# A change to a kernel

A Trainium2 kernel in Tile for eight cores. Each change is traced through the code before it is run; then its result is given, and at the end why.

## The inputs

From the reference program:

~~~python
kernel_name = 'mk_flamingo_gated_d1_seqx_r4_9f9e9b'
~~~

The reference program's inputs, by name, type and shape, before any split over the cores:

~~~text
x: bfloat16 [4, 1024, 256]
ctx_1024: bfloat16 [4, 154, 256]
g_xattn: bfloat16 [1]
g_ffn: bfloat16 [1]
L0_xattn_Wq: bfloat16 [256, 256]
L0_xattn_bq: bfloat16 [256]
L0_xattn_Wk: bfloat16 [256, 256]
L0_xattn_bk: bfloat16 [256]
L0_xattn_Wv: bfloat16 [256, 256]
L0_xattn_bv: bfloat16 [256]
L0_xattn_Wo: bfloat16 [256, 256]
L0_xattn_bo: bfloat16 [256]
L0_ffn_W1: bfloat16 [256, 1024]
L0_ffn_b1: bfloat16 [1024]
L0_ffn_A1: bfloat16 [3, 256, 8]
L0_ffn_B1: bfloat16 [3, 8, 1024]
L0_ffn_R1: bfloat16 [256, 3]
L0_ffn_W2: bfloat16 [1024, 256]
L0_ffn_b2: bfloat16 [256]
L0_ffn_A2: bfloat16 [3, 1024, 8]
L0_ffn_B2: bfloat16 [3, 8, 256]
L0_ffn_R2: bfloat16 [1024, 3]
~~~

## The kernel

This version passes the check below. Lines that stand in the diff are not repeated here, as marked.

~~~python
import numpy as np
import ml_dtypes
from concourse import bass, mybir
from concourse.libnrt import PhysicalAddress, logical_to_physical_core_id
from concourse.kernels.custom_comms.operand import get_peer_info
BF = mybir.dt.bfloat16
F32 = mybir.dt.float32
ACTF = mybir.ActivationFunctionType
ALU = mybir.AluOpType
AX = mybir.AxisListType
D = 256
T = 512
NT = 4
H = 16
HD = 16
HV = HD + 1
S = 154
S0 = 128
SR = S - S0
FF = 1024
NX = 3
RK = 8
MR = 32
NZ = NX * RK
# ... lines 25 to 31 stand in the diff
        "ctx_1024": (("core_a", "core_b"), None, None),
    }
def _tables():
    half = HD // 2
    base = (np.arange(0, HD, 2, dtype=np.float64) + 0.4 * HD) / (1.4 * HD)
    inv = 1.0 / 10000.0 ** (np.arange(half, dtype=np.float64) / half)
    def tab(pos, down, mul):
        sc = base[:, None] ** (pos[None, :] / 256.0)
        if down:
            sc = 1.0 / sc
        ang = inv[:, None] * pos[None, :]
        c = np.repeat(np.cos(ang) * sc * mul, 2, axis=0)
        s = np.repeat(np.sin(ang) * sc * mul, 2, axis=0)
        return np.stack([np.tile(c, (8, 1)), np.tile(s, (8, 1))], axis=1)
    tok = (np.arange(128)[None, :] * NT + np.arange(NT)[:, None]).reshape(-1)
    q = np.stack([tab(tok + hb * T, False, HD**-0.5) for hb in range(2)])
    k = tab(np.arange(S), True, 1.0)
    ident = np.eye(128)
    rot = np.zeros((128, 128))
    for i in range(64):
        rot[2 * i + 1, 2 * i] = -1.0
        rot[2 * i, 2 * i + 1] = 1.0
    mask = (np.arange(128)[:, None] // HD == np.arange(8)[None, :]).astype(np.float64)
    b = lambda a: np.ascontiguousarray(a).astype(ml_dtypes.bfloat16)
    return b(q.reshape(2, 128, 2 * T)), b(np.concatenate([ident, rot, mask, k.reshape(128, 2 * S)], axis=1))
def kernel(tc, ins, outs):
    nc = tc.nc
    out = outs[0]
    qtab_np, const_np = _tables()
    qtab_d = nc.inline_tensor(qtab_np, name="qtab_c")
    const_d = nc.inline_tensor(const_np, name="const_c")
# ... lines 63 to 72 stand in the diff
        eps = wp.tile([128, 1], F32, name="eps")
        nc.vector.memset(eps[:], 1e-5)
        x_sb = wp.tile([128, NT, D], BF, name="x_sb")
        xv = ins["x"][0].rearrange("(p j) d -> p j d", j=NT)
        wn = {}
        def load_w(n):
            wn[n] = wp.tile([128, 2, D], BF, name="n" + n)
            nc.sync.dma_start(out=wn[n][:], in_=ins["L0_xattn_" + n].rearrange("(c p) e -> p c e", p=128))
        const = wp.tile([128, 264 + 2 * S], BF, name="const")
        ctx0 = wp.tile([128, D], BF, name="ctx0")
        ctx1 = wp.tile([128, D], BF, name="ctx1")
        nc.vector.memset(ctx1[:], 0.0)
        bqk = wp.tile([128, 4], BF, name="bqk")
        bv = wp.tile([128, 2], BF, name="bv")
        bo = wp.tile([128, D], BF, name="bo")
        g = wp.tile([128, 2], BF, name="g")
        qtab = wp.tile([128, 2, T], BF, name="qtab")
        w1 = wp.tile([128, 2, FF], BF, name="w1")
        w2 = wp.tile([128, 8, NW], BF, name="w2")
        a1t = wp.tile([128, NX, 2, RK], BF, name="a1t")
        r1t = wp.tile([128, 2, NX], BF, name="r1t")
        a2t = wp.tile([128, NX, 8, RK], BF, name="a2t")
        r2t = wp.tile([128, 8, NX], BF, name="r2t")
        b1a = wp.tile([128, FF], BF, name="b1a")
        b2a = wp.tile([128, D], BF, name="b2a")
        kr = wp.tile([128, H, 32], BF, name="kr")
        vaug = wp.tile([128, H, HV], BF, name="vaug")
        vrem = wp.tile([128, 4, 4, HV], BF, name="vrem")
        zg = [wp.tile([128, NT, 128], BF, name=f"zg{k}") for k in range(2)]
        with nc.allow_non_contiguous_dma(reason="small bias columns"):
            nc.gpsimd.dma_start(out=bqk[:, 0:2], in_=ins["L0_xattn_bq"].rearrange("(c p) -> p c", p=128))
            nc.gpsimd.dma_start(out=bqk[:, 2:4], in_=ins["L0_xattn_bk"].rearrange("(c p) -> p c", p=128))
        nc.gpsimd.memset(kr[:], 0.0)
        nc.gpsimd.memset(b1a[:], 0.0)
        nc.gpsimd.memset(b2a[:], 0.0)
# ... lines 108 to 122 stand in the diff
            load_w("Wo")
            nc.sync.dma_start(out=bv[:], in_=ins["L0_xattn_bv"].rearrange("(c p) -> p c", p=128))
            nc.sync.dma_start(out=bo[:], in_=ins["L0_xattn_bo"][:].partition_broadcast(128))
            nc.sync.dma_start(out=g[:, 0:1], in_=ins["g_xattn"][:].partition_broadcast(128))
            nc.sync.dma_start(out=g[:, 1:2], in_=ins["g_ffn"][:].partition_broadcast(128))
            nc.sync.dma_start(out=w1[:], in_=ins["L0_ffn_W1"].rearrange("(p c) h -> p c h", c=2))
            nc.sync.dma_start(out=a1t[:], in_=ins["L0_ffn_A1"].rearrange("e (p c) r -> p e c r", c=2))
            nc.sync.dma_start(out=r1t[:], in_=ins["L0_ffn_R1"].rearrange("(p c) e -> p c e", c=2))
            nc.sync.dma_start(out=b1a[0:NZ, :], in_=ins["L0_ffn_B1"].rearrange("e r h -> (e r) h"))
            nc.sync.dma_start(out=b1a[NZ : NZ + 1, :], in_=ins["L0_ffn_b1"][None, :])
            nc.sync.dma_start(out=w2[:, :, 0:D], in_=ins["L0_ffn_W2"].rearrange("(p c) o -> p c o", c=8))
            nc.sync.dma_start(out=a2t[:], in_=ins["L0_ffn_A2"].rearrange("e (p c) r -> p e c r", c=8))
            nc.sync.dma_start(out=r2t[:], in_=ins["L0_ffn_R2"].rearrange("(p c) e -> p c e", c=8))
            nc.sync.dma_start(out=b2a[0:NZ, :], in_=ins["L0_ffn_B2"].rearrange("e r h -> (e r) h"))
            nc.sync.dma_start(out=b2a[NZ : NZ + 1, :], in_=ins["L0_ffn_b2"][None, :])
        ident = const[:, 0:128]
# ... lines 139 to 145 stand in the diff
        nc.gpsimd.memset(vrem[:], 0.0)
        for i in range(4):
# ... lines 148 to 348 stand in the diff
        x1 = wp.tile([128, NT, D], BF, name="x1")
        x1T = wp.tile([128, 2, T], BF, name="x1T")
        rs2 = wp.tile([128, NT, 2], F32, name="rs2")
# ... lines 352 to 382 stand in the diff
                else:
# ... lines 384 to 450 stand in the diff
            recv = cc.sems[k]
            for arm in tc.SwitchCoreId([mybir.EngineType.Pool, mybir.EngineType.SP], n=256):
                rank = arm.logical % 8
                if rank == 0:
                    if k == 0:
                        cc.wait_entry_barrier(synchronizes=[])
                    total = 0
                    me = arm.logical
                    for r in range(1, 8):
                        src = PhysicalAddress.from_phys(
                            logical_to_physical_core_id(me + r, arm.node_id_4, trn_type="TRN2"), node_id=arm.pa.node_id
                        )
                        total += bin(get_peer_info(src, arm.pa).peer_dma_mask & mask_bits).count("1")
                    cc.wait_inc(recv, total, acquire=[every[k][:]])
                    nc.sync.dma_start(out=ov[:, 0, j0:j1, :], in_=mine[:, j0:j1, :])
                    nc.sync.dma_start(out=ov[:, 1:8, j0:j1, :], in_=every[k][:])
                else:
                    dst = PhysicalAddress.from_phys(
                        logical_to_physical_core_id(arm.logical - rank, arm.node_id_4, trn_type="TRN2"),
                        node_id=arm.pa.node_id,
                    )
                    to = get_peer_info(arm.pa, dst)
                    cc.remote_dma(
                        every[k][:, rank - 1], mine[:, j0:j1, :], remote_sem=recv,
                        pid=to.peer_pid, routing_id=to.peer_routing_id, dma_engine_mask=to.peer_dma_mask & mask_bits,
# ... lines 476 to 494 stand in the diff
~~~

## The check

Each version is built for the chip and then run in the instruction-level simulator with its race detector on. The run must end, and the outputs must be finite and agree with the reference within bounds. A version can fail by a data race, a semaphore race, a deadlock, NaN or inf, wrong values, a read of memory that it has not written, or a refusal by the build. The simulator fills memory that was never written with NaN and refuses most reads of bytes that still belong to an earlier tile. Tile gives a tile its slot at its first write; tiles of one tag take their slots in the order in which the code first writes them, while other ready work may be reordered; a deadlock over slots is found when the kernel is built.

## Change 1, to the kernel above

~~~diff
--- before.py
+++ after.py
@@ -25,7 +25,13 @@
 NW = D + NZ + NX
 QGROUPS = ((0, 1), (1, 2), (2, 4))
 PIECES = ((0, 2), (2, 3), (3, 4))
-SBLOCKS = tuple(range(4 * i, 4 * i + 4) for i in range(5))
+SC_AT = (
+    (7.3, 7.7, 8.75, 9.1, 9.45),
+    (11.1, 11.6, 12.1, 12.6, 13.1),
+    (15.0, 15.6, 16.2, 16.8, 17.4),
+    (18.2, 18.8, 19.4, 20.0, 20.6),
+)
+POST_AT = (10.9, 14.0, 18.2, 21.6)
 def input_shard_spec():
     return {
         "x": (("core_a", "core_b"), "hbm", None),
@@ -63,10 +69,7 @@
     with (
         tc.sbuf_pool(name="w", bufs=1) as wp,
         tc.sbuf_pool(name="tmp", bufs=3) as tp,
-        tc.psum_pool(name="sc", bufs=3) as bp,
-        tc.psum_pool(name="z", bufs=1) as zp,
-        tc.psum_pool(name="acc", bufs=2) as ap,
-        tc.psum_pool(name="ps", bufs=2) as pp,
+        tc.psum_pool(name="ps", bufs=8) as pp,
     ):
         warm = wp.tile([128, 256], BF, name="warm")
         nc.vector.memset(warm[:], 0.0)
@@ -108,15 +111,14 @@
         nc.sync.dma_start(out=x_sb[:, 0:2, :], in_=xv[:, 0:2, :])
         nc.sync.dma_start(out=const[:], in_=const_d[:, :])
         load_w("Wq")
+        load_w("Wk")
         nc.sync.dma_start(out=ctx0[:], in_=ins["ctx_1024"][0, 0:S0, :])
         nc.sync.dma_start(out=ctx1[:SR, :], in_=ins["ctx_1024"][0, S0:S, :])
-        load_w("Wk")
         pid = nc.scalar.partition_id()
-        nc.scalar.dma_start(
-            out=qtab[:],
-            in_=qtab_d[bass.ds(pid % 2, 1)].rearrange("o p (a t) -> p (o a) t", a=2),
-        )
+        qsrc = qtab_d[bass.ds(pid % 2, 1)].rearrange("o p (a t) -> p (o a) t", a=2)
+        nc.scalar.dma_start(out=qtab[:, :, 0:256], in_=qsrc[:, :, 0:256])
         nc.scalar.preload_act_table_set("natural_log_exp_and_others")
+        nc.scalar.dma_start(out=qtab[:, :, 256:512], in_=qsrc[:, :, 256:512])
         with nc.allow_non_contiguous_dma(reason="small weights"):
             load_w("Wv")
             nc.sync.dma_start(out=x_sb[:, 2:4, :], in_=xv[:, 2:4, :])
@@ -139,7 +141,7 @@
         rotm = const[:, 128:256]
         mask8 = const[:, 256:264]
         ktab = const[:, 264:].rearrange("p (a s) -> p a s", a=2)
-        ps = ap.tile([128, 256], F32, name="acc")
+        ps = pp.tile([128, 256], F32, name="ps")
         for i in range(13):
             nc.tensor.matmul(ps[:], warm[:, 0:128], warm[:], start=True, stop=True)
         nc.gpsimd.memset(vaug[:], 1.0)
@@ -148,201 +150,213 @@
             nc.gpsimd.memset(vrem[32 * i : 32 * i + SR, :, i, HD:], 1.0)
         maskm = wp.tile([128, 8, S0], BF, name="maskm")
         nc.gpsimd.tensor_copy(maskm[:], mask8.unsqueeze(2).to_broadcast([128, 8, S0]))
-        def stats(src, tag, n):
+        steps = []
+        def step(t, fn, *args):
+            steps.append((t, len(steps), fn, args))
+        tl = {}
+        def copy_act(dst, src):
+            nc.scalar.copy(dst, src)
+        def copy_dve(dst, src):
+            nc.vector.tensor_copy(dst, src)
+        xn = wp.tile([128, NT, D], BF, name="xn")
+        xnT = wp.tile([128, 2, T], BF, name="xnT")
+        qx = wp.tile([128, 2, T], BF, name="qx")
+        def bn(src, tag, n):
             st = tp.tile([128, n, 6], F32, name="st" + tag)
             mv = tp.tile([128, n, 2], F32, name="mv" + tag)
-            lv = tp.tile([128, n], F32, name="lv" + tag)
             for j in range(n):
                 nc.vector.bn_stats(st[:, j, :], src[:, j, :])
                 nc.vector.bn_aggr(mv[:, j, :], st[:, j, :])
+            return mv
+        def logvar(mv, tag, n):
+            lv = tp.tile([128, n], F32, name="lv" + tag)
             nc.scalar.activation(lv[:], mv[:, :, 1], ACTF.Ln, bias=eps[:])
-            return mv, lv
-        def layernorm(src, dst, j0, j1):
+            return lv
+        def ln_stats(j0, j1):
+            tl["mv", j0] = bn(x_sb[:, j0:j1, :], "1", j1 - j0)
+        def ln_rstd(j0, j1):
+            lv = logvar(tl["mv", j0], "1", j1 - j0)
+            rs = tl["rs", j0] = tp.tile([128, j1 - j0], F32, name="rs")
+            nc.scalar.activation(rs[:], lv[:], ACTF.Exp, scale=-0.5)
+        def ln_apply(j0, j1):
+            mv, rs = tl["mv", j0], tl["rs", j0]
+            for j in range(j1 - j0):
+                nc.vector.tensor_scalar(
+                    xn[:, j0 + j, :], x_sb[:, j0 + j, :], mv[:, j, 0:1], rs[:, j : j + 1], ALU.subtract, ALU.mult
+                )
+        def tr_tokens(key, src, strided, j0, j1):
             n = j1 - j0
-            mv, lv = stats(src[:, j0:j1, :], "1", n)
-            rs = tp.tile([128, n], F32, name="rs")
-            nc.scalar.activation(rs[:], lv[:], ACTF.Exp, scale=-0.5)
-            for j in range(n):
-                nc.vector.tensor_scalar(
-                    dst[:, j0 + j, :], src[:, j0 + j, :], mv[:, j, 0:1], rs[:, j : j + 1], ALU.subtract, ALU.mult
-                )
-        def transpose_tokens(src, dst, strided, j0, j1, copy):
-            n = j1 - j0
-            ps = pp.tile([128, 2, n, 128], BF, name="ps")
+            ps = tl[key] = pp.tile([128, 2, n, 128], BF, name="ps")
             for c in range(2):
                 for j in range(n):
                     cols = src[:, j0 + j, c::2] if strided else src[:, j0 + j, c * 128 : (c + 1) * 128]
                     nc.tensor.transpose(ps[:, c, j, :], cols, ident)
-            copy(dst[:, :, j0 * 128 : j1 * 128], ps[:].rearrange("p c j t -> p c (j t)"))
-        xn = wp.tile([128, NT, D], BF, name="xn")
-        xnT = wp.tile([128, 2, T], BF, name="xnT")
-        qx = wp.tile([128, 2, T], BF, name="qx")
-        wqkT = {}
-        def transpose_qk(n, copies):
-            w = wp.tile([128, 2, 2, 256], BF, name=n + "T")
-            for c in range(2):
-                ps = bp.tile([128, 2, 256], F32, name="sc")
+        def tr_copy(key, dst, j0, j1, copy):
+            copy(dst[:, :, j0 * 128 : j1 * 128], tl[key][:].rearrange("p c j t -> p c (j t)"))
+        wqkT = {n: wp.tile([128, 2, 2, 256], BF, name=n + "T") for n in ("Wq", "Wk")}
+        wvT = wp.tile([128, 2, D], BF, name="wvT")
+        woT = wp.tile([128, 2, D], BF, name="woT")
+        def tr_qk(n, c):
+            ps = tl[n, c] = pp.tile([128, 2, 256], F32, name="ps")
+            for fc in range(2):
+                nc.tensor.matmul(ps[:, fc, :], wn[n][:, fc, c::2], const[:, 0:256], start=True, stop=True)
+        def tr_vo(n):
+            ps = tl[n] = pp.tile([128, 2, D], F32, name="ps")
+            for c in range(2):
                 for fc in range(2):
-                    nc.tensor.matmul(ps[:, fc, :], wn[n][:, fc, c::2], const[:, 0:256], start=True, stop=True)
-                copies[c](w[:, c], ps[:])
-            wqkT[n] = w
-        def qproj(j0, j1, act=(), eng=None):
+                    src = wn[n][:, fc, c::2] if n == "Wv" else wn[n][:, fc, c * 128 : (c + 1) * 128]
+                    nc.tensor.matmul(ps[:, c, fc * 128 : (fc + 1) * 128], src, ident, start=True, stop=True)
+        bcol = wp.tile([128, 2, 4], F32, name="bcol")
+        def bias_cols():
+            ps = tl["bcol"] = pp.tile([128, 2, 4], F32, name="ps")
+            nc.tensor.matmul(ps[:, 0, :], ident, bqk[:], start=True, stop=True)
+            nc.tensor.matmul(ps[:, 1, :], rotm, bqk[:], start=True, stop=True)
+        def q_mm(j0, j1, fc):
             c0, c1 = j0 * 128, j1 * 128
-            n = c1 - c0
-            qt = tp.tile([128, 2, 2, n], BF, name="qt")
-            for fc in range(2):
-                ps = pp.tile([128, 2, n], F32, name="ps")
+            ps = tl["q", j0, fc] = pp.tile([128, 2, c1 - c0], F32, name="ps")
+            for r in range(2):
+                for c in range(2):
+                    nc.tensor.matmul(
+                        ps[:, r, :], wqkT["Wq"][:, c, fc, r * 128 : (r + 1) * 128], xnT[:, c, c0:c1],
+                        start=(c == 0), stop=(c == 1),
+                    )
+        def q_bias_act(j0, j1, fc):
+            qt = tl["qt", j0, fc] = tp.tile([128, 2, (j1 - j0) * 128], BF, name="qt")
+            for r in range(2):
+                nc.scalar.activation(qt[:, r, :], tl["q", j0, fc][:, r, :], ACTF.Identity, bias=bcol[:, r, fc : fc + 1])
+        def q_rope(j0, j1, fc, dve):
+            c0, c1 = j0 * 128, j1 * 128
+            if dve:
+                qt = tp.tile([128, 2, c1 - c0], BF, name="qt")
                 for r in range(2):
-                    for c in range(2):
-                        nc.tensor.matmul(
-                            ps[:, r, :], wqkT["Wq"][:, c, fc, r * 128 : (r + 1) * 128], xnT[:, c, c0:c1],
-                            start=(c == 0), stop=(c == 1),
-                        )
-                for r in range(2):
-                    if fc in act:
-                        nc.scalar.activation(qt[:, fc, r, :], ps[:, r, :], ACTF.Identity, bias=bcol[:, r, fc : fc + 1])
-                    else:
-                        nc.vector.scalar_tensor_tensor(
-                            qt[:, fc, r, :], ps[:, r, :], bcol[:, r, fc : fc + 1], qtab[:, r, c0:c1], ALU.add, ALU.mult
-                        )
-                if fc in act:
-                    nc.vector.tensor_tensor(qt[:, fc], qt[:, fc], qtab[:, :, c0:c1], ALU.mult)
-                (eng or nc.vector).tensor_tensor(qx[:, fc, c0:c1], qt[:, fc, 0, :], qt[:, fc, 1, :], ALU.add)
-        layernorm(x_sb, xn, *QGROUPS[0])
-        transpose_qk("Wq", (nc.scalar.copy, nc.scalar.copy))
-        transpose_tokens(xn, xnT, True, *QGROUPS[0], nc.vector.tensor_copy)
-        bcol = wp.tile([128, 2, 4], F32, name="bcol")
+                    nc.vector.scalar_tensor_tensor(
+                        qt[:, r, :], tl["q", j0, fc][:, r, :], bcol[:, r, fc : fc + 1], qtab[:, r, c0:c1], ALU.add, ALU.mult
+                    )
+            else:
+                qt = tl["qt", j0, fc]
+                nc.vector.tensor_tensor(qt[:], qt[:], qtab[:, :, c0:c1], ALU.mult)
+            nc.vector.tensor_tensor(qx[:, fc, c0:c1], qt[:, 0, :], qt[:, 1, :], ALU.add)
         cT = wp.tile([128, 2, 2, 128], BF, name="cT")
-        ps = pp.tile([128, 2, 2, 128], BF, name="ps")
-        for c in range(2):
-            nc.tensor.transpose(ps[:, c, 0, :], ctx0[:, c::2], ident)
-            nc.tensor.transpose(ps[:, c, 1, :], ctx1[:, c::2], ident)
-        nc.vector.tensor_copy(cT[:, :, 0, :], ps[:, :, 0, :])
-        nc.vector.tensor_copy(
-            cT[:, :, 1, :].rearrange("p c (i s) -> p c i s", i=4),
-            ps[:, :, 1, 0:32].unsqueeze(2).to_broadcast([128, 2, 4, 32]),
-        )
-        transpose_qk("Wk", (nc.vector.tensor_copy, nc.scalar.copy))
-        ps = ap.tile([128, 2, 4], F32, name="acc")
-        nc.tensor.matmul(ps[:, 0, :], ident, bqk[:], start=True, stop=True)
-        nc.tensor.matmul(ps[:, 1, :], rotm, bqk[:], start=True, stop=True)
-        nc.vector.tensor_copy(bcol[:], ps[:])
         cTf = cT[:].rearrange("p c a s -> p c (a s)")
         kt = wp.tile([128, 2, 2, S], BF, name="kt")
         kx = wp.tile([128, 2, S], BF, name="kx")
         kblk = wp.tile([128, H, S0], BF, name="kblk")
-        def kproj(fc):
-            ps = bp.tile([128, 2, S], F32, name="sc")
+        def ctx_tr():
+            ps = tl["ctx"] = pp.tile([128, 2, 2, 128], BF, name="ps")
+            for c in range(2):
+                nc.tensor.transpose(ps[:, c, 0, :], ctx0[:, c::2], ident)
+                nc.tensor.transpose(ps[:, c, 1, :], ctx1[:, c::2], ident)
+        def ctx_copy():
+            ps = tl["ctx"]
+            nc.vector.tensor_copy(cT[:, :, 0, :], ps[:, :, 0, :])
+            nc.vector.tensor_copy(
+                cT[:, :, 1, :].rearrange("p c (i s) -> p c i s", i=4),
+                ps[:, :, 1, 0:32].unsqueeze(2).to_broadcast([128, 2, 4, 32]),
+            )
+        def k_mm(fc):
+            ps = tl["k", fc] = pp.tile([128, 2, S], F32, name="ps")
             for r in range(2):
                 for c in range(2):
                     nc.tensor.matmul(
                         ps[:, r, :], wqkT["Wk"][:, c, fc, r * 128 : (r + 1) * 128], cTf[:, c, 0:S],
                         start=(c == 0), stop=(c == 1),
                     )
+        def k_bias(fc):
             for r in range(2):
-                nc.scalar.activation(kt[:, fc, r, :], ps[:, r, :], ACTF.Identity, bias=bcol[:, r, 2 + fc : 3 + fc])
+                nc.scalar.activation(
+                    kt[:, fc, r, :], tl["k", fc][:, r, :], ACTF.Identity, bias=bcol[:, r, 2 + fc : 3 + fc]
+                )
+        def k_rope(fc):
             nc.vector.tensor_tensor(kt[:, fc], kt[:, fc], ktab, ALU.mult)
             nc.vector.tensor_tensor(kx[:, fc, :], kt[:, fc, 0, :], kt[:, fc, 1, :], ALU.add)
-        def kmask(fc, i):
+        def k_mask(fc, i):
             nc.vector.tensor_tensor(
                 kblk[:, fc * 8 + i * 4 : fc * 8 + i * 4 + 4, :],
                 kx[:, fc, 0:S0].unsqueeze(1).to_broadcast([128, 4, S0]), maskm[:, i * 4 : i * 4 + 4, :], ALU.mult,
             )
-        P = [[None] * 20 for _ in range(NT)]
-        def scores_exp(j):
-            c0, c1 = j * 128, j * 128 + 128
-            for rng in SBLOCKS:
-                ps = bp.tile([128, len(rng), 128], F32, name="sc")
-                p = tp.tile([128, len(rng), 128], BF, name="p", bufs=15)
-                for k, b in enumerate(rng):
-                    if b < H:
-                        lhs, fc = kblk[:, b, :], b // 8
-                    else:
-                        i = b - H
-                        lhs, fc = kr[:, 4 * i : 4 * i + 4, :].rearrange("p h s -> p (h s)"), i // 2
-                    nc.tensor.matmul(ps[:, k, :], lhs, qx[:, fc, c0:c1], start=True, stop=True)
-                    P[j][b] = p[:, k, :]
-                nc.scalar.activation(p[:], ps[:], ACTF.Exp)
-                yield
-        def prep(j0, j1, act, eng):
-            layernorm(x_sb, xn, j0, j1)
-            transpose_tokens(xn, xnT, True, j0, j1, nc.vector.tensor_copy)
-            qproj(j0, j1, act, eng)
-        sc = scores_exp(0)
-        kproj(0)
-        qproj(*QGROUPS[0], (1,))
-        kmask(0, 0)
-        kproj(1)
-        next(sc)
-        kmask(0, 1)
-        next(sc)
-        kmask(1, 0)
-        next(sc)
-        kmask(1, 1)
-        nc.vector.tensor_tensor(
-            kr[:].rearrange("p (c h) s -> p c h s", c=2)[:, :, :, 0:SR],
-            kx[:, :, S0:].unsqueeze(2).to_broadcast([128, 2, 8, SR]),
-            maskm[:, :, 0:SR].unsqueeze(1).to_broadcast([128, 2, 8, SR]),
-            ALU.mult,
-        )
-        next(sc)
-        next(sc)
-        prep(*QGROUPS[1], (), nc.vector)
-        wvT = wp.tile([128, 2, D], BF, name="wvT")
-        woT = wp.tile([128, 2, D], BF, name="woT")
+        def k_rem():
+            nc.vector.tensor_tensor(
+                kr[:].rearrange("p (c h) s -> p c h s", c=2)[:, :, :, 0:SR],
+                kx[:, :, S0:].unsqueeze(2).to_broadcast([128, 2, 8, SR]),
+                maskm[:, :, 0:SR].unsqueeze(1).to_broadcast([128, 2, 8, SR]),
+                ALU.mult,
+            )
         v1 = wp.tile([128, D], BF, name="v1")
-        def transpose_vo(n, w, copy):
-            ps = ap.tile([128, 2, D], F32, name="acc")
-            for c in range(2):
-                for fc in range(2):
-                    src = wn[n][:, fc, c::2] if n == "Wv" else wn[n][:, fc, c * 128 : (c + 1) * 128]
-                    nc.tensor.matmul(ps[:, c, fc * 128 : (fc + 1) * 128], src, ident, start=True, stop=True)
-            copy(w[:], ps[:])
-        transpose_vo("Wv", wvT, nc.scalar.copy)
-        ps = ap.tile([128, 2, D], F32, name="acc")
-        for i in range(2):
-            for c in range(2):
-                nc.tensor.matmul(ps[:, i, :], cT[:, c, i, :], wvT[:, c, :], start=(c == 0), stop=(c == 1))
-        nc.scalar.copy(vaug[:, :, 0:HD], ps[:, 0, :].rearrange("p (h d) -> p h d", h=H))
-        nc.scalar.copy(v1[:], ps[:, 1, :])
-        for k in range(4):
-            nc.gpsimd.tensor_copy(
-                vrem[32 * k : 32 * k + 32, :, k, 0:HD],
-                v1[32 * k : 32 * k + 32, :].rearrange("p (g i d) -> p g i d", g=4, i=4)[:, :, k, :],
-            )
-        prep(*QGROUPS[2], (), nc.gpsimd)
-        transpose_vo("Wo", woT, nc.scalar.copy)
+        def v_mm():
+            ps = tl["v"] = pp.tile([128, 2, D], F32, name="ps")
+            for i in range(2):
+                for c in range(2):
+                    nc.tensor.matmul(ps[:, i, :], cT[:, c, i, :], wvT[:, c, :], start=(c == 0), stop=(c == 1))
+        def v_copy(i):
+            if i == 0:
+                nc.scalar.copy(vaug[:, :, 0:HD], tl["v"][:, 0, :].rearrange("p (h d) -> p h d", h=H))
+            else:
+                nc.scalar.copy(v1[:], tl["v"][:, 1, :])
+                for k in range(4):
+                    nc.gpsimd.tensor_copy(
+                        vrem[32 * k : 32 * k + 32, :, k, 0:HD],
+                        v1[32 * k : 32 * k + 32, :].rearrange("p (g i d) -> p g i d", g=4, i=4)[:, :, k, :],
+                    )
         bvr = wp.tile([128, 2, 128], BF, name="bvr")
-        nc.gpsimd.tensor_copy(bvr[:], bv[:].unsqueeze(2).to_broadcast([128, 2, 128]))
-        ps = ap.tile([128, D], F32, name="acc")
-        for fc in range(2):
-            nc.tensor.matmul(ps[:], bvr[:, fc, :], woT[:, fc, :], start=(fc == 0), stop=(fc == 1))
         crow = wp.tile([128, D], BF, name="crow")
-        nc.vector.tensor_tensor(crow[:], ps[:], bo[:], ALU.add)
-        for z in zg:
-            nc.gpsimd.memset(z[:], 0.0)
+        def crow_mm():
+            nc.gpsimd.tensor_copy(bvr[:], bv[:].unsqueeze(2).to_broadcast([128, 2, 128]))
+            ps = tl["crow"] = pp.tile([128, D], F32, name="ps")
+            for fc in range(2):
+                nc.tensor.matmul(ps[:], bvr[:, fc, :], woT[:, fc, :], start=(fc == 0), stop=(fc == 1))
+        def crow_add():
+            nc.vector.tensor_tensor(crow[:], tl["crow"][:], bo[:], ALU.add)
+        tg = wp.tile([128, 2], F32, name="tg")
+        def tanh_exp():
+            nc.scalar.activation(tg[:], g[:], ACTF.Exp, scale=2.0)
+        def tanh_rest():
+            nc.vector.tensor_scalar(tg[:], tg[:], 1.0, None, ALU.add)
+            nc.vector.reciprocal(tg[:], tg[:])
+            nc.vector.tensor_scalar(tg[:], tg[:], -2.0, 1.0, ALU.mult, ALU.add)
         nones = wp.tile([128, 128], BF, name="nones")
-        nc.gpsimd.memset(nones[:], -1.0)
-        for q in range(2):
-            ps = ap.tile([128, 512], F32, name="acc")
-            for c in range(2):
-                nc.tensor.matmul(ps[:], nones[:], w1[:, c, q * 512 : (q + 1) * 512], start=(c == 0), stop=(c == 1))
-            nc.scalar.copy(b1a[MR : MR + 1, q * 512 : (q + 1) * 512], ps[MR : MR + 1, :])
         ar1 = wp.tile([128, 2, NZ + NX], BF, name="ar1")
         ar1r = wp.tile([128, 2, NZ + NX], BF, name="ar1r")
-        nc.gpsimd.tensor_scalar(
-            ar1r[:, :, 0:NZ].rearrange("p c (e r) -> p e c r", e=NX), a1t[:], 1.0 / RK, None, ALU.mult
-        )
-        nc.gpsimd.tensor_copy(ar1r[:, :, NZ:], r1t[:])
-        ps = ap.tile([128, NZ + NX], F32, name="acc")
-        for c in range(2):
-            nc.tensor.matmul(ps[:], nones[:], ar1r[:, c, :], start=(c == 0), stop=(c == 1))
-        for c in range(2):
-            nc.vector.scalar_tensor_tensor(ar1[:, c, :], ps[:], 1.0 / D, ar1r[:, c, :], ALU.mult, ALU.add)
-        nc.gpsimd.tensor_scalar(
-            w2[:, :, D : D + NZ].rearrange("p c (e r) -> p e c r", e=NX), a2t[:], 1.0 / RK, None, ALU.mult
-        )
-        nc.gpsimd.tensor_copy(w2[:, :, D + NZ :], r2t[:])
+        def pool_ffn():
+            nc.gpsimd.memset(nones[:], -1.0)
+            for z in zg:
+                nc.gpsimd.memset(z[:], 0.0)
+            nc.gpsimd.tensor_scalar(
+                ar1r[:, :, 0:NZ].rearrange("p c (e r) -> p e c r", e=NX), a1t[:], 1.0 / RK, None, ALU.mult
+            )
+            nc.gpsimd.tensor_copy(ar1r[:, :, NZ:], r1t[:])
+            nc.gpsimd.tensor_scalar(
+                w2[:, :, D : D + NZ].rearrange("p c (e r) -> p e c r", e=NX), a2t[:], 1.0 / RK, None, ALU.mult
+            )
+            nc.gpsimd.tensor_copy(w2[:, :, D + NZ :], r2t[:])
+        def w1_sum(q):
+            ps = tl["w1s", q] = pp.tile([128, 512], F32, name="ps")
+            for c in range(2):
+                nc.tensor.matmul(ps[:], nones[:], w1[:, c, q * 512 : (q + 1) * 512], start=(c == 0), stop=(c == 1))
+        def w1_sum_copy(q):
+            nc.scalar.copy(b1a[MR : MR + 1, q * 512 : (q + 1) * 512], tl["w1s", q][MR : MR + 1, :])
+        def ar_sum():
+            ps = tl["ars"] = pp.tile([128, NZ + NX], F32, name="ps")
+            for c in range(2):
+                nc.tensor.matmul(ps[:], nones[:], ar1r[:, c, :], start=(c == 0), stop=(c == 1))
+        def ar_centre():
+            for c in range(2):
+                nc.vector.scalar_tensor_tensor(ar1[:, c, :], tl["ars"][:], 1.0 / D, ar1r[:, c, :], ALU.mult, ALU.add)
+        P = [[None] * 20 for _ in range(NT)]
+        def scores(j, q):
+            c0, c1 = j * 128, j * 128 + 128
+            ps = tl["s", j, q] = pp.tile([128, 4, 128], F32, name="ps")
+            for k in range(4):
+                if q < 4:
+                    b = 4 * q + k
+                    lhs, fc = kblk[:, b, :], b // 8
+                else:
+                    lhs, fc = kr[:, 4 * k : 4 * k + 4, :].rearrange("p h s -> p (h s)"), k // 2
+                nc.tensor.matmul(ps[:, k, :], lhs, qx[:, fc, c0:c1], start=True, stop=True)
+        def exps(j, q):
+            p = tp.tile([128, 4, 128], BF, name="p", bufs=20)
+            nc.scalar.activation(p[:], tl["s", j, q][:], ACTF.Exp)
+            for k in range(4):
+                P[j][4 * q + k] = p[:, k, :]
         at = wp.tile([128, NT, D], BF, name="at")
         rc = wp.tile([128, NT, H], F32, name="rc")
         aT = wp.tile([128, 2, T], BF, name="aT")
@@ -352,31 +366,8 @@
         zT = wp.tile([128, 2, NT, 128], BF, name="zT")
         hT = wp.tile([128, 8, T], BF, name="hT")
         mine = wp.tile([128, NT, D], BF, name="mine")
-        tg = wp.tile([128, 2], F32, name="tg")
-        nc.scalar.activation(tg[:], g[:], ACTF.Exp, scale=2.0)
-        nc.vector.tensor_scalar(tg[:], tg[:], 1.0, None, ALU.add)
-        nc.vector.reciprocal(tg[:], tg[:])
-        nc.vector.tensor_scalar(tg[:], tg[:], -2.0, 1.0, ALU.mult, ALU.add)
-        def gates(zl, l, j):
-            nm = tp.tile([128, 1], F32, name="nm")
-            ge = tp.tile([128, NX], F32, name="ge")
-            gs = tp.tile([128, 1], F32, name="gs")
-            nc.vector.tensor_reduce(nm[:], zl[:, NZ:], AX.X, ALU.max, negate=True)
-            nc.vector.tensor_tensor(nm[:], nm[:], rs2[:, j, 0:1], ALU.mult)
-            nc.scalar.activation(ge[:], zl[:, NZ:], ACTF.Exp, bias=nm[:], scale=rs2[:, j, 0:1], accum_out=gs[:])
-            nc.vector.reciprocal(gs[:], gs[:])
-            nc.vector.scalar_tensor_tensor(
-                zg[l][:, j, 0:NZ].rearrange("p (e r) -> p e r", e=NX),
-                zl[:, 0:NZ].rearrange("p (e r) -> p e r", e=NX),
-                gs[:], ge[:].unsqueeze(2).to_broadcast([128, NX, RK]), ALU.mult, ALU.mult,
-            )
-        def gates_t(l, j):
-            pz = pp.tile([128, 128], BF, name="ps")
-            nc.tensor.transpose(pz[:], zg[l][:, j, :], ident)
-            nc.vector.tensor_copy(zT[:, l, j, :], pz[:])
-        def post(j):
-            t0, t1 = j * 128, j * 128 + 128
-            ps = ap.tile([128, H * HV], F32, name="acc")
+        def av_mm(j):
+            ps = tl["av", j] = pp.tile([128, H * HV], F32, name="ps")
             for b in range(20):
                 if b < H:
                     o, rhs = ps[:, b * HV : (b + 1) * HV], vaug[:, b, :]
@@ -384,67 +375,182 @@
                     i = b - H
                     o, rhs = ps[:, i * 4 * HV : (i + 1) * 4 * HV], vrem[:, i].rearrange("p h d -> p (h d)")
                 nc.tensor.matmul(o, P[j][b], rhs, start=(b == 0), stop=(b >= H), skip_group_check=True)
-            psv = ps[:].rearrange("p (h d) -> p h d", h=H)
+        def av_norm(j):
+            psv = tl["av", j][:].rearrange("p (h d) -> p h d", h=H)
             nc.vector.reciprocal(rc[:, j, :].unsqueeze(2), psv[:, :, HD:])
             nc.vector.tensor_tensor(
                 at[:, j, :].rearrange("p (h d) -> p h d", h=H), psv[:, :, 0:HD],
                 rc[:, j, :].unsqueeze(2).to_broadcast([128, H, HD]), ALU.mult,
             )
-            yield
-            transpose_tokens(at, aT, False, j, j + 1, nc.scalar.copy)
-            yield
-            ps = pp.tile([128, D], F32, name="ps")
+        def wo_mm(j):
+            ps = tl["wo", j] = pp.tile([128, D], F32, name="ps")
             nc.tensor.matmul(ps[:], ident, crow[:], start=True, stop=False)
             for fc in range(2):
-                nc.tensor.matmul(ps[:], aT[:, fc, t0:t1], woT[:, fc, :], start=False, stop=(fc == 1))
-            nc.vector.scalar_tensor_tensor(x1[:, j, :], ps[:], tg[:, 0:1], x_sb[:, j, :], ALU.mult, ALU.add)
-            yield
-            transpose_tokens(x1, x1T, True, j, j + 1, nc.scalar.copy)
-            mv, lv = stats(x1[:, j : j + 1, :], "2", 1)
+                nc.tensor.matmul(ps[:], aT[:, fc, j * 128 : j * 128 + 128], woT[:, fc, :], start=False, stop=(fc == 1))
+        def residual(j):
+            nc.vector.scalar_tensor_tensor(x1[:, j, :], tl["wo", j][:], tg[:, 0:1], x_sb[:, j, :], ALU.mult, ALU.add)
+        def stats2(j):
+            tl["mv2", j] = bn(x1[:, j : j + 1, :], "2", 1)
+        def scales2(j):
+            mv = tl["mv2", j]
+            lv = logvar(mv, "2", 1)
             nc.scalar.activation(rs2[:, j, 0:1], lv[:], ACTF.Exp, scale=-0.5)
             for z in zg:
                 nc.scalar.activation(z[:, j, NZ : NZ + 1], lv[:], ACTF.Exp, scale=0.5)
             nc.gpsimd.tensor_copy(zg[0][:, j, MR : MR + 1], mv[:, 0, 0:1])
             nc.gpsimd.tensor_tensor(rs2[:, j, 1:2], rs2[:, j, 0:1], tg[:, 1:2], ALU.mult)
-            yield
-            psz = zp.tile([128, NZ + NX], F32, name="z")
-            for c in range(2):
-                nc.tensor.matmul(psz[:], x1T[:, c, t0:t1], ar1[:, c, :], start=(c == 0), stop=(c == 1))
-            gates(psz[:], 0, j)
-            hs = []
-            for q in range(2):
-                ps = bp.tile([128, 4, 128], F32, name="sc")
-                hs.append(ps)
-                for k in range(4):
-                    for c in range(2):
-                        nc.tensor.matmul(
-                            ps[:, k, :], w1[:, c, 4 * q + k :: 8], x1T[:, c, t0:t1], start=(k == 0 and c == 0), stop=False,
-                            skip_group_check=True,
-                        )
-            yield
-            gates_t(0, j)
-            for q in range(2):
-                for k in range(4):
+        def z1_mm(j):
+            ps = tl["z", 0, j] = pp.tile([128, NZ + NX], F32, name="ps")
+            for c in range(2):
+                nc.tensor.matmul(ps[:], x1T[:, c, j * 128 : j * 128 + 128], ar1[:, c, :], start=(c == 0), stop=(c == 1))
+        def gate_max(l, j):
+            z = tl["z", l, j]
+            nm = tl["nm", l, j] = tp.tile([128, 1], F32, name="nm")
+            nc.vector.tensor_reduce(nm[:], z[:, NZ:], AX.X, ALU.max, negate=True)
+            nc.vector.tensor_tensor(nm[:], nm[:], rs2[:, j, 0:1], ALU.mult)
+        def gate_exp(l, j):
+            ge = tl["ge", l, j] = tp.tile([128, NX], F32, name="ge")
+            gs = tl["gs", l, j] = tp.tile([128, 1], F32, name="gs")
+            nc.scalar.activation(
+                ge[:], tl["z", l, j][:, NZ:], ACTF.Exp, bias=tl["nm", l, j][:], scale=rs2[:, j, 0:1], accum_out=gs[:]
+            )
+        def gate_mul(l, j):
+            z, ge, gs = tl["z", l, j], tl["ge", l, j], tl["gs", l, j]
+            nc.vector.reciprocal(gs[:], gs[:])
+            nc.vector.scalar_tensor_tensor(
+                zg[l][:, j, 0:NZ].rearrange("p (e r) -> p e r", e=NX),
+                z[:, 0:NZ].rearrange("p (e r) -> p e r", e=NX),
+                gs[:], ge[:].unsqueeze(2).to_broadcast([128, NX, RK]), ALU.mult, ALU.mult,
+            )
+        def gate_tr(l, j):
+            ps = tl["zT", l, j] = pp.tile([128, 128], BF, name="ps")
+            nc.tensor.transpose(ps[:], zg[l][:, j, :], ident)
+        def gate_copy(l, j):
+            nc.vector.tensor_copy(zT[:, l, j, :], tl["zT", l, j][:])
+        def w1_mm(j, q):
+            ps = tl["h", j, q] = pp.tile([128, 4, 128], F32, name="ps")
+            for k in range(4):
+                for c in range(2):
                     nc.tensor.matmul(
-                        hs[q][:, k, :], b1a[:, 4 * q + k :: 8], zT[:, 0, j, :], start=False, stop=True, skip_group_check=True
-                    )
-                if q:
-                    nc.vector.tensor_scalar(hT[:, 4 * q : 4 * q + 4, t0:t1], hs[q][:], 0.0, None, ALU.max)
-                else:
-                    nc.scalar.activation(hT[:, 4 * q : 4 * q + 4, t0:t1], hs[q][:], ACTF.Relu)
-            yield
-            psz = zp.tile([128, NZ + NX], F32, name="z")
-            for c8 in range(8):
-                nc.tensor.matmul(psz[:], hT[:, c8, t0:t1], w2[:, c8, D:NW], start=(c8 == 0), stop=(c8 == 7))
-            gates(psz[:], 1, j)
-            ps = ap.tile([128, D], F32, name="acc")
-            for c8 in range(8):
-                nc.tensor.matmul(ps[:], hT[:, c8, t0:t1], w2[:, c8, 0:D], start=(c8 == 0), stop=False)
-            yield
-            gates_t(1, j)
-            nc.tensor.matmul(ps[:], zT[:, 1, j, :], b2a[:], start=False, stop=True)
-            nc.vector.scalar_tensor_tensor(mine[:, j, :], ps[:], rs2[:, j, 1:2], x1[:, j, :], ALU.mult, ALU.add)
-            yield
+                        ps[:, k, :], w1[:, c, 4 * q + k :: 8], x1T[:, c, j * 128 : j * 128 + 128],
+                        start=(k == 0 and c == 0), stop=False, skip_group_check=True,
+                    )
+        def b1_mm(j, q):
+            ps = tl["h", j, q]
+            for k in range(4):
+                nc.tensor.matmul(
+                    ps[:, k, :], b1a[:, 4 * q + k :: 8], zT[:, 0, j, :], start=False, stop=True, skip_group_check=True
+                )
+        def relu(j, q):
+            dst = hT[:, 4 * q : 4 * q + 4, j * 128 : j * 128 + 128]
+            if q:
+                nc.vector.tensor_scalar(dst, tl["h", j, q][:], 0.0, None, ALU.max)
+            else:
+                nc.scalar.activation(dst, tl["h", j, q][:], ACTF.Relu)
+        def z2_mm(j, q):
+            if q == 0:
+                tl["z", 1, j] = pp.tile([128, NZ + NX], F32, name="ps")
+            for c8 in range(4 * q, 4 * q + 4):
+                nc.tensor.matmul(
+                    tl["z", 1, j][:], hT[:, c8, j * 128 : j * 128 + 128], w2[:, c8, D:NW], start=(c8 == 0), stop=(c8 == 7)
+                )
+        def w2_mm(j, q):
+            if q == 0:
+                tl["y", j] = pp.tile([128, D], F32, name="ps")
+            for c8 in range(4 * q, 4 * q + 4):
+                nc.tensor.matmul(
+                    tl["y", j][:], hT[:, c8, j * 128 : j * 128 + 128], w2[:, c8, 0:D], start=(c8 == 0), stop=False
+                )
+        def b2_mm(j):
+            nc.tensor.matmul(tl["y", j][:], zT[:, 1, j, :], b2a[:], start=False, stop=True)
+        def final(j):
+            nc.vector.scalar_tensor_tensor(mine[:, j, :], tl["y", j][:], rs2[:, j, 1:2], x1[:, j, :], ALU.mult, ALU.add)
+        def post(j, s):
+            step(s, av_mm, j)
+            step(s + 0.60, av_norm, j)
+            step(s + 1.40, tr_tokens, ("aT", j), at, False, j, j + 1)
+            step(s + 1.70, tr_copy, ("aT", j), aT, j, j + 1, copy_act)
+            step(s + 2.15, wo_mm, j)
+            step(s + 2.60, residual, j)
+            step(s + 3.05, stats2, j)
+            step(s + 3.10, tr_tokens, ("x1T", j), x1, True, j, j + 1)
+            step(s + 3.40, tr_copy, ("x1T", j), x1T, j, j + 1, copy_act)
+            step(s + 3.60, scales2, j)
+            step(s + 3.75, z1_mm, j)
+            step(s + 4.00, gate_max, 0, j)
+            step(s + 4.20, gate_exp, 0, j)
+            step(s + 4.55, w1_mm, j, 0)
+            step(s + 4.60, gate_mul, 0, j)
+            step(s + 5.10, gate_tr, 0, j)
+            step(s + 5.15, w1_mm, j, 1)
+            step(s + 5.30, gate_copy, 0, j)
+            step(s + 5.65, b1_mm, j, 0)
+            step(s + 5.90, relu, j, 0)
+            step(s + 5.92, b1_mm, j, 1)
+            step(s + 6.20, relu, j, 1)
+            step(s + 6.60, z2_mm, j, 0)
+            step(s + 6.65, w2_mm, j, 0)
+            step(s + 6.95, z2_mm, j, 1)
+            step(s + 7.10, w2_mm, j, 1)
+            step(s + 7.20, gate_max, 1, j)
+            step(s + 7.45, gate_exp, 1, j)
+            step(s + 7.80, gate_mul, 1, j)
+            step(s + 8.15, gate_tr, 1, j)
+            step(s + 8.35, gate_copy, 1, j)
+            step(s + 8.60, b2_mm, j)
+            step(s + 8.75, final, j)
+        for t, (j0, j1) in zip((2.60, 3.30, 11.5), QGROUPS):
+            step(t, ln_stats, j0, j1)
+        for t, (j0, j1) in zip((3.30, 3.85, 12.3), QGROUPS):
+            step(t, ln_rstd, j0, j1)
+        for t, (j0, j1) in zip((3.60, 9.40, 12.5), QGROUPS):
+            step(t, ln_apply, j0, j1)
+        for t, (j0, j1) in zip((4.20, 9.70, 13.0), QGROUPS):
+            step(t, tr_tokens, ("xnT", j0), xn, True, j0, j1)
+            step(t + 0.2, tr_copy, ("xnT", j0), xnT, j0, j1, copy_dve)
+        for t, n, c, cp in ((3.4, "Wq", 0, copy_act), (3.8, "Wq", 1, copy_act), (4.5, "Wk", 0, copy_dve), (4.7, "Wk", 1, copy_act)):
+            step(t, tr_qk, n, c)
+            step(t + 0.4, lambda n, c, cp: cp(wqkT[n][:, c], tl[n, c][:]), n, c, cp)
+        step(4.30, bias_cols)
+        step(4.65, lambda: nc.vector.tensor_copy(bcol[:], tl["bcol"][:]))
+        step(4.80, ctx_tr)
+        step(5.30, ctx_copy)
+        for t, (j0, j1), act in ((5.2, QGROUPS[0], (1,)), (10.1, QGROUPS[1], (1,)), (13.6, QGROUPS[2], ())):
+            for fc in range(2):
+                step(t + 0.1 * fc, q_mm, j0, j1, fc)
+                if fc in act:
+                    step(t + 0.3, q_bias_act, j0, j1, fc)
+                step({0: 5.9, 1: 10.4, 2: 14.0}[j0] + (1.0 if j0 == 2 else 1.75 - 1.05 * (j0 == 1)) * fc, q_rope, j0, j1, fc, fc not in act)
+        for fc in range(2):
+            step(5.9 + 0.3 * fc, k_mm, fc)
+            step(6.0 + 0.55 * fc, k_bias, fc)
+            step(6.6 + 1.4 * fc, k_rope, fc)
+            for i in range(2):
+                step((6.95, 7.3, 8.4, 8.75)[2 * fc + i], k_mask, fc, i)
+        step(9.1, k_rem)
+        step(6.5, tr_vo, "Wv")
+        step(7.1, lambda: copy_act(wvT[:], tl["Wv"][:]))
+        step(7.65, v_mm)
+        step(8.2, v_copy, 0)
+        step(8.5, v_copy, 1)
+        step(9.3, tr_vo, "Wo")
+        step(9.9, lambda: copy_act(woT[:], tl["Wo"][:]))
+        step(10.5, crow_mm)
+        step(11.4, crow_add)
+        step(9.0, tanh_exp)
+        step(10.0, tanh_rest)
+        step(5.0, pool_ffn)
+        for q in range(2):
+            step(10.7 + 0.6 * q, w1_sum, q)
+            step(11.6 + 0.6 * q, w1_sum_copy, q)
+        step(12.0, ar_sum)
+        step(12.2, ar_centre)
+        for j, times in enumerate(SC_AT):
+            for q, t in enumerate(times):
+                step(t, scores, j, q)
+                step(t + 0.3, exps, j, q)
+        for j, t in enumerate(POST_AT):
+            post(j, t)
         every = [wp.tile([128, 7, j1 - j0, D], BF, name=f"every{k}") for k, (j0, j1) in enumerate(PIECES)]
         ov = out.rearrange("b (hh p j) d -> p (b hh) j d", p=128, j=NT)
         def send(cc, k, j0, j1):
@@ -476,19 +582,10 @@
                     )
         mask_bits = 0xFFFF
         with tc.collective(replica_groups=[list(range(8))], shared_outs=[e[:] for e in every], sems=len(PIECES)) as cc:
-            steps = []
-            posts = [post(j) for j in range(NT)]
-            for j in range(NT):
-                if j >= 1:
-                    sc = scores_exp(j)
-                    steps += [(3 * (j - 1) + 0.5 * k, 0, sc) for k in range(5)]
-                steps += [(3 * j + k, 1, posts[j]) for k in range(8)]
-            left = sorted(range(len(steps)), key=lambda i: steps[i][:2])
-            for i in left:
-                next(steps[i][2])
-                if steps[i][2] in posts:
-                    j = posts.index(steps[i][2])
-                    if steps[i][0] == 3 * j + 7:
+            with tc.manual_schedule(engines={mybir.EngineType.PE, mybir.EngineType.Activation, mybir.EngineType.DVE}):
+                for t, _, fn, args in sorted(steps, key=lambda st: st[:2]):
+                    fn(*args)
+                    if fn is final:
                         for k, (j0, j1) in enumerate(PIECES):
-                            if j1 == j + 1:
+                            if j1 == args[0] + 1:
                                 send(cc, k, j0, j1)
~~~

### Trace

1. The hunks, in order.
 - Constants: `SBLOCKS` is replaced by the time tables `SC_AT` and `POST_AT`.
 - Pools: the four PSUM pools (3+1+2+2) become one, `tc.psum_pool(name="ps", bufs=8)`.
 - Loads: `load_w("Wk")` moves before the ctx loads, and the qtab load is split at column 256.
 - Warm-up: its tile moves to tag `ps`.
 - Body: straight code and generators become functions registered with `step(t, fn, ...)`. PSUM tiles pass through `tl`, tag `p` has 20 slots, and `qt` is per fc.
 - Post: `post(j)` becomes 32 timed steps, followed by the registrations.
 - Tail: sorted steps run under `tc.manual_schedule` for PE, Activation and DVE, with `send` after `final`.

2. PSUM space. The widest `ps` tiles are `[128, 512]` F32, `[128, 4, 128]` F32, and `[128, 2, 256]` F32 for `q_mm` of group (2,4). Each is 2048 bytes, one bank. The `[128, 2, n, 128]` BF tile at n=2 is 1024 bytes. Eight slots of 2 KiB make 16 KiB, exactly what the Trainium skill gives a partition. No matmul output leaves its bank.

3. qtab halves. `qtab[:, :, 0:256]` and `qtab[:, :, 256:512]` cover the 512 columns. `q_rope` reads `c0:c1` = 0:128, 128:256 and 256:512, so no group lacks a writer. `qsrc` keeps `p (o a) t`, shape [128, 2, 512], and both slices match their destinations.

4. Could a consumer be emitted before its producer? The order is `sorted(steps, key=lambda st: st[:2])`. The front:
 - Stats 2.60, rstd 3.30, apply 3.60, transpose 4.20, copy 4.4 for group 0.
 - Wq transposes 3.4 and 3.8, with copies 3.8 and 4.2.
 - bcol 4.30, copied at 4.65.
 - Wk 4.5 and 4.7, copied 4.9 and 5.1.
 - ctx 4.80, copied at 5.30.
 - `q_mm` 5.2 and 5.3 follow xnT (4.4) and WqT (4.2).
 - `q_bias_act` for fc 1 at 5.5 creates `tl["qt",0,1]`, which `q_rope` reads at 5.9+1.75=7.65. For fc 0, `dve` is True and a local `qt` is made at 5.9.

5. K side and first scores. `k_mm` 5.9 and 6.2 follow cT and WkT. Bias is at 6.0 and 6.55, rope at 6.6 and 8.0, masks at 6.95, 7.3, 8.4 and 8.75, and `k_rem` at 9.1. Scores for j=0:
 - 7.3 needs kblk 0–3 (6.95) and qx fc 0 (5.9).
 - 7.7 needs 4–7 (7.3).
 - 8.75 needs 8–11 (8.4) and qx fc 1 (7.65).
 - 9.1 needs 12–15 (8.75).
 - 9.45 needs `kr` (9.1).
 Every one is met.

6. Later tiles.
 - Group 1: apply 9.40, transpose 9.70, copy 9.9, `q_mm` 10.1/10.2, rope 10.4 and 10.4+0.70=11.1. Scores j=1 start at 11.1 with fc 0 and need fc 1 first at 12.1.
 - Group 2: stats 11.5, rstd 12.3, apply 12.5, copy 13.2, `q_mm` 13.6/13.7, rope 14.0 and 15.0. Scores j=2 need fc 0 at 15.0 and fc 1 at 16.2.
 - j=3 starts at 18.2.
 - `av_mm` runs at 10.9, 14.0, 18.2 and 21.6; the last exps of its tile are at 9.75, 13.4, 17.7 and 20.9, so every `P[j][b]` is set.

7. Shared operands of post 0.
 - wvT 7.1, `v_mm` 7.65, `v_copy` 8.2/8.5 before `av_mm` 10.9.
 - woT 9.9, `crow_mm` 10.5, `crow_add` 11.4 before `wo_mm` 13.05.
 - `tanh_rest` 10.0 before `residual` 13.5.
 - `pool_ffn` 5.0 writes `nones`, `ar1r`, the tail of `w2` and the zeros of `zg` before `w1_sum` 10.7, `ar_sum` 12.0 and `scales2` 14.5.
 - `ar_centre` 12.2 before `z1_mm` 14.65. The b1a row copies, 11.6 and 12.2, precede `b1_mm` 16.55.

8. Inside `post`: `scales2` s+3.60 precedes `gate_max` s+4.00, `gate_exp` 4.20, `gate_mul` 4.60, `gate_tr` 5.10, `gate_copy` 5.30, `b1_mm` 5.65 and 5.92, `relu` 5.90 and 6.20. `z2_mm` q=0 at 6.60 reads hT chunks 0–3 and q=1 at 6.95 reads 4–7. `gate_max` 1 at 7.20 follows the last accumulate. `b2_mm` 8.60 follows `gate_copy` 8.35, and `final` 8.75 is last. No read is early.

9. Accumulation bits. Do interleaved groups clear each other? z2, y and the two h tiles are separate tiles, each with its own bank, so a start in one leaves the others. Within h, only k=0, c=0 has start; the other columns overwrite on clear bits and later add. `q_mm` starts r=1 only after r=0 is complete, and the skill says a clear touches bits, not data. The av groups use one start, then disjoint columns for `b < H`, and the last four matmuls add onto those columns. Sums stay right.

10. Could eight slots deadlock, given that PE is now in fixed order? Live tiles by emission time:
 - At 5.3: q00, q01, with ctx leaving; three.
 - At 11.3: crow (to 11.4), w1s0 (11.6), av0 (11.5), s10 (11.4), w1s1; five.
 - At 16.2: h00, h01, wo1, s22, with zT leaving; about five.
 - At 18.55: z1_0 (to 18.7), y0 (to 19.65), z0_1 (to 18.6), av2 (to 18.8), h10; five, s30 having ended at 18.5.
 - At 19.15: y0, h10, zT for (1,0) and for (0,1), h11; five.
 - Post 3 overlaps only post 2 and no scores; no more.
 The peak stays well under eight, and all last accesses in that order are emitted after their producers.

11. A harder case is strict rotation. After y0 (17.55) come z0_1, s30, av2, h10, s31, zT(1,0), zT(0,1), and the eighth is h11 at 19.15. Under a ring, h11 would wait for y0, whose `b2_mm` is later on PE at 19.5: a cycle. But slots come from a free pool at first write, so h11 may take the slot of s30, av2 or z0_1, long finished. The ring premise does not hold, so the suspicion falls.

12. SBUF rings. `p` has 20 tiles in all for 20 slots, so none is reused; growth is 5 KiB against a `qt` that shrinks. Tags `mv1` and `rs` have three tiles for three slots. `mv2`, `nm`, `ge` and `gs` overlap at most twice with three slots. `qt` holds at most two at once.

13. PSUM collisions. `z` is read by DVE, then ACT, then DVE in a dependent chain: `nm` feeds `gate_exp`, and `ge` feeds `gate_mul`. The two `v_copy` reads are both on ACT. The q tile of each fc has one reading engine. Tile orders same-bank accesses across engines anyway.

14. Operands. GpSimd still handles SBUF only (`bvr`, `mv`, `vrem`, `ar1r`). DVE ops with two tensor inputs take at most one from PSUM: `q_rope` pairs `tl["q"...]` with qtab, `gate_mul` pairs z with ge.

15. Sends. `final` for j=1, 2, 3 runs at 22.75, 26.95 and 30.35 and matches `j1 == args[0] + 1` for k=0, 1, 2 once each. `mine[:, 0:2]` is complete at the first. Rank 0's Pool work for `scales2(3)` at 25.2 comes after `wait_inc` of piece 0, but its peers do not depend on that work, so the wait ends. Whether `manual_schedule` restricts the arms cannot be read from the printed lines; they name Pool and SP, outside its engine set.

16. Weighing. No early read, slot shortage or bit clobber was found. The riskiest access is `w1_mm(1,1)` taking a slot while `tl["y", 0]` is open; the free-pool allocation with five live tiles closes it. The forecast is a pass, with a deadlock over slots or a builder objection as the remaining doubt.

Verdict before the run: it passes the check (chance of passing: 82 in 100).

### Result

The version passed the check.

## Why change 1 passed

A near version deadlocked:

~~~text
concourse.bass_interp.DeadlockException: Deadlock detected!
Tile z_687 (needed by I-688, InstMatmult from kernel.py::408) is waiting for a slot of tag 'z' (without tag= or offset=, a tile's tag is its name) of pool 'z' (bufs=1); all of that tag's slots are held by z_668.
If the tiles on a line above must be live at the same time, raise bufs= for their tag or give some of them another tag.
Core 0, ins I-689, InstMatmult from kernel.py::408 deadlocked waiting for instruction I-688, InstMatmult from kernel.py::408 to start in instruction I-689
[cut]
~~~

From that version to this one (the hunks that bear on the fault; 12 others are left out):

~~~diff
--- before.py
+++ after.py
@@ -70,8 +70,5 @@
         tc.sbuf_pool(name="w", bufs=1) as wp,
         tc.sbuf_pool(name="tmp", bufs=3) as tp,
-        tc.psum_pool(name="sc", bufs=3) as bp,
-        tc.psum_pool(name="z", bufs=1) as zp,
-        tc.psum_pool(name="acc", bufs=2) as ap,
-        tc.psum_pool(name="ps", bufs=2) as pp,
+        tc.psum_pool(name="ps", bufs=8) as pp,
     ):
         warm = wp.tile([128, 256], BF, name="warm")
@@ -404,5 +401,5 @@
             nc.gpsimd.tensor_tensor(rs2[:, j, 1:2], rs2[:, j, 0:1], tg[:, 1:2], ALU.mult)
         def z1_mm(j):
-            ps = tl["z", 0, j] = zp.tile([128, NZ + NX], F32, name="z")
+            ps = tl["z", 0, j] = pp.tile([128, NZ + NX], F32, name="ps")
             for c in range(2):
                 nc.tensor.matmul(ps[:], x1T[:, c, j * 128 : j * 128 + 128], ar1[:, c, :], start=(c == 0), stop=(c == 1))
@@ -453,5 +450,5 @@
         def z2_mm(j, q):
             if q == 0:
-                tl["z", 1, j] = zp.tile([128, NZ + NX], F32, name="z")
+                tl["z", 1, j] = pp.tile([128, NZ + NX], F32, name="ps")
             for c8 in range(4 * q, 4 * q + 4):
                 nc.tensor.matmul(
~~~

The risk was two gate tiles open at once while the order on PE is fixed. `step(s + 6.60, z2_mm, j, 0)` with `POST_AT` puts the first write of `tl["z", 1, 0]` at 17.50, and `gate_mul` last reads it at 18.70. `step(s + 3.75, z1_mm, j)` first writes `tl["z", 0, 1]` at 17.75.

The near version gave both one slot, `tc.psum_pool(name="z", bufs=1)`. `z1_mm(1)` then waits on a slot held by a tile whose second half, `z2_mm(0, 1)` at 17.85, stands behind it on PE. The message names z_687 waiting for tag 'z' held by z_668, and line 408 of the near version is the matmul in `z1_mm`, so z_687 is a first-gate tile. The post numbers, `tl["z", 0, 1]` against `tl["z", 1, 0]`, are read from the step times.

`tc.psum_pool(name="ps", bufs=8)` and `name="ps"` on both tiles keep this right: at 18.55 five tiles are live. Posts 2 and 3 would clash too, 24.80 to 26.00 against 25.35, there through DVE, where `gate_max(0, 3)` at 25.60 stands ahead of the freeing `gate_mul`; this is not run.

The rule, from the message, is that tiles live together need their own slots. The kernel before the change also had `bufs=1`, but its generators reached the next post's first z tile at 3j+7, after the second z tile and its gates at 3j+6, and had no manual schedule.

On a chip. No chip run of this version is shown, and a pass in the simulator leaves that open.

The trace in hindsight. The forecast was right. Step 10 decided it: it counts z1_0 and z0_1 together at 18.55, and five tiles against eight slots recounts correctly. Step 1 is false in "32 timed steps": `post` registers 33. Step 10 is false in "Post 3 overlaps only post 2": post 1 runs to 22.75 and post 3 starts at 21.60, though the live tiles there stay below five. Step 15 argues as if `wait_inc` held Pool until the count came: by default `cc.wait_inc` executes nothing and holds no engine; later accesses to `every[k]` wait for the count. The pass settles the slot doubt of step 11, whose ring order would have blocked h11, and the builder doubt of step 16. What `manual_schedule` does to the arms rested on unprinted behaviour.

To carry over. When steps are put into a fixed engine order by time, list for each PSUM tag the first write and last access of every tile, and check that, where all of that tag's slots are held, no write needing a slot, and no work that waits for that write, stands ahead on its engine of the work that frees the slot.
